# A change to a kernel

A Trainium2 kernel in Tile for eight cores. Each change is traced through the code before it is run; then its result is given, and at the end why.

## The inputs

From the reference program:

~~~python
kernel_name = 'mk_seq_preln_d2_jaxref_r8_c6674a'
~~~

The reference program's inputs, by name, type and shape, before any split over the cores:

~~~text
L0_attn_x: bfloat16 [32, 256, 128]
L0_attn_Wkqv: bfloat16 [16, 128, 264]
L0_attn_bkqv: bfloat16 [16, 264]
L0_attn_Wp: bfloat16 [128, 128]
L0_attn_bp: bfloat16 [128]
L0_ffn_gate_w: bfloat16 [16, 128]
L0_ffn_e_bias: bfloat16 [16]
L0_ffn_gate_proj: bfloat16 [16, 64, 128]
L0_ffn_up_proj: bfloat16 [16, 64, 128]
L0_ffn_down_proj: bfloat16 [16, 128, 64]
L0_ffn_shared_gate_w: bfloat16 [64, 128]
L0_ffn_shared_up_w: bfloat16 [64, 128]
L0_ffn_shared_down_w: bfloat16 [128, 64]
L1_attn_wq: bfloat16 [128, 128]
L1_attn_wk: bfloat16 [128, 128]
L1_attn_wv: bfloat16 [128, 128]
L1_attn_wo: bfloat16 [128, 128]
L1_ffn_w1: bfloat16 [128, 512]
L1_ffn_b1: bfloat16 [512]
L1_ffn_w2: bfloat16 [512, 128]
L1_ffn_b2: bfloat16 [128]
~~~

## The kernel

This version passes the check below.

~~~python
import math
from concourse import mybir
import concourse.bass as bass
dt = mybir.dt
A = mybir.AluOpType
AF = mybir.ActivationFunctionType
AX = mybir.AxisListType
BF = dt.bfloat16
F32 = dt.float32
NB = 4
NT = 2
H = 16
def input_shard_spec():
    return {"L0_attn_x": (("core_a", "core_b", "hbm"), None, None)}
def kernel(tc, ins, outs):
    nc = tc.nc
    V, S, G, T = nc.vector, nc.scalar, nc.gpsimd, nc.tensor
    out = outs[0]
    from contextlib import ExitStack
    with ExitStack() as es:
        es.enter_context(nc.allow_low_precision(reason="bf16 operands"))
        wp = es.enter_context(tc.sbuf_pool(name="w", bufs=1))
        sb = es.enter_context(tc.sbuf_pool(name="sb", bufs=2))
        ps = es.enter_context(tc.psum_pool(name="ps", bufs=1))
        def big(name="big"):
            return ps.tile([128, 1024], F32, name=name, tag="big", bufs=2)
        def qs(name="qs", dtype=F32):
            return ps.tile([128, 512 if dtype == F32 else 1024], dtype, name=name, tag="qs", bufs=2)
        def sm(name="sm", dtype=F32):
            return ps.tile([128, 512 if dtype == F32 else 1024], dtype, name=name, tag="sm", bufs=1)
        def acc(name="acc"):
            return ps.tile([128, 512], F32, name=name, tag="acc", bufs=1)
        nc.scalar.preload_act_table_set("natural_log_exp_and_others")
        x0 = wp.tile([128, NB, NT, 128], BF, name="x0")
        xin = ins["L0_attn_x"].rearrange("b (t p) d -> p b t d", p=128)
        wkqv = wp.tile([128, H, 264], BF, name="wkqv")
        wsrc = ins["L0_attn_Wkqv"].rearrange("h d e -> d h e")
        nc.sync.dma_start(out=x0[:, 0:2], in_=xin[:, 0:2])
        nc.scalar.dma_start(out=wkqv[:, 0:4], in_=wsrc[:, 0:4])
        bq = wp.tile([16, 264], BF, name="bq")
        nc.gpsimd.dma_start(out=bq[:], in_=ins["L0_attn_bkqv"][:, :])
        nc.sync.dma_start(out=wkqv[:, 4:8], in_=wsrc[:, 4:8])
        nc.sync.dma_start(out=x0[:, 2:4], in_=xin[:, 2:4])
        nc.sync.dma_start(out=wkqv[:, 8:12], in_=wsrc[:, 8:12])
        nc.sync.dma_start(out=wkqv[:, 12:16], in_=wsrc[:, 12:16])
        bvr = wp.tile([1, 128], BF, name="bvr")
        nc.sync.dma_start(out=bvr[:].rearrange("p (h e) -> p h e", e=8),
                          in_=ins["L0_attn_bkqv"][:, 256:264].unsqueeze(0))
        wpj = wp.tile([128, 128], BF, name="wpj")
        nc.sync.dma_start(out=wpj[:], in_=ins["L0_attn_Wp"][:, :])
        bpr = wp.tile([1, 128], BF, name="bpr")
        nc.sync.dma_start(out=bpr[:], in_=ins["L0_attn_bp"][:].unsqueeze(0))
        gwn = wp.tile([16, 128], BF, name="gwn")
        nc.sync.dma_start(out=gwn[:], in_=ins["L0_ffn_gate_w"][:, :])
        b1n = wp.tile([4, 128], BF, name="b1n")
        nc.sync.dma_start(out=b1n[:], in_=ins["L1_ffn_b1"].rearrange("(c p) -> c p", p=128))
        ebr = wp.tile([128, 16], BF, name="ebr")
        nc.sync.dma_start(out=ebr[:], in_=ins["L0_ffn_e_bias"][:].unsqueeze(0).to_broadcast([128, 16]))
        gpn = sb.tile([128, 8, 128], BF, name="gpn", tag="z2", bufs=3)
        nc.sync.dma_start(out=gpn[:], in_=ins["L0_ffn_gate_proj"].rearrange("(a e) i h -> (e i) a h", e=2))
        upn = sb.tile([128, 8, 128], BF, name="upn", tag="z2", bufs=3)
        nc.sync.dma_start(out=upn[:], in_=ins["L0_ffn_up_proj"].rearrange("(a e) i h -> (e i) a h", e=2))
        dpn = sb.tile([128, 16, 64], BF, name="dpn", tag="z2", bufs=3)
        nc.sync.dma_start(out=dpn[:], in_=ins["L0_ffn_down_proj"].rearrange("e h i -> h e i"))
        sgu = wp.tile([128, 128], BF, name="sgu")
        nc.sync.dma_start(out=sgu[0:64], in_=ins["L0_ffn_shared_gate_w"][:, :])
        nc.sync.dma_start(out=sgu[64:128], in_=ins["L0_ffn_shared_up_w"][:, :])
        sdn = wp.tile([128, 64], BF, name="sdn")
        nc.sync.dma_start(out=sdn[:], in_=ins["L0_ffn_shared_down_w"][:, :])
        wl1 = wp.tile([128, 4, 128], BF, name="wl1")
        for i, n in enumerate(("wq", "wk", "wv", "wo")):
            nc.sync.dma_start(out=wl1[:, i], in_=ins["L1_attn_" + n][:, :])
        w1 = wp.tile([128, 512], BF, name="w1")
        nc.sync.dma_start(out=w1[:], in_=ins["L1_ffn_w1"][:, :])
        w2 = wp.tile([128, 4, 128], BF, name="w2")
        nc.sync.dma_start(out=w2[:], in_=ins["L1_ffn_w2"].rearrange("(c p) d -> p c d", p=128))
        b2r = wp.tile([1, 128], BF, name="b2r")
        nc.sync.dma_start(out=b2r[:], in_=ins["L1_ffn_b2"][:].unsqueeze(0))
        ident = wp.tile([128, 128], BF, name="ident")
        G.memset(ident[:], 1.0)
        G.affine_select(ident[:], ident[:], pattern=[[1, 128]], compare_op=A.is_equal, fill=0.0,
                        base=0, channel_multiplier=-1)
        ones = wp.tile([1, 256], BF, name="ones")
        G.memset(ones[:], 1.0)
        mhalf = wp.tile([128, 2], F32, name="mhalf")
        G.memset(mhalf[:], -0.5)
        epsb = wp.tile([128, 1], F32, name="epsb")
        V.memset(epsb[:], 1e-5)
        warm = wp.tile([128, 512], BF, name="warm")
        V.memset(warm[:], 0.0)
        pwarm = big("pwarm")
        for i in range(9):
            T.matmul(pwarm[:, 0:512], lhsT=warm[:, 0:128], rhs=warm[:])
        def ln_stats(xt, b0, nb):
            st = sb.tile([128, nb, NT, 6], F32, name="st", bufs=4)
            mv = sb.tile([128, nb, NT, 2], F32, name="mv", bufs=4)
            for b in range(nb):
                for t in range(NT):
                    V.bn_stats(st[:, b, t], xt[:, b0 + b, t])
            for b in range(nb):
                for t in range(NT):
                    V.bn_aggr(mv[:, b, t], st[:, b, t])
            return mv
        def rstd_pool(mv):
            rs = sb.tile([128, NT], F32, name="rs", bufs=4)
            G.tensor_scalar(rs[:], mv[:, 0, :, 1], 1e-5, None, A.add)
            G.tensor_tensor(rs[:], rs[:], mhalf[:], A.pow)
            return rs
        def ln_apply(xt, b, mv, rs, xT, neng, ceng, pt):
            xh = sb.tile([128, NT, 128], BF, name="xh", bufs=3)
            if neng == "act":
                nb_ = sb.tile([128, NT], F32, name="nb_", bufs=3)
                V.scalar_tensor_tensor(nb_[:], mv[:, :, 0], -1.0, rs, A.mult, A.mult)
            for t in range(NT):
                if neng == "act":
                    S.activation(xh[:, t], xt[:, b, t], AF.Identity, bias=nb_[:, t:t + 1], scale=rs[:, t:t + 1])
                else:
                    neng.tensor_scalar(xh[:, t], xt[:, b, t], mv[:, t, 0:1], rs[:, t:t + 1], A.subtract, A.mult)
            for t in range(NT):
                T.transpose(pt[:, 128 * t:128 * t + 128], xh[:, t], ident[:])
            (S.copy if ceng == "act" else V.tensor_copy)(xT[:, 256 * b:256 * b + 256], pt[:, 0:256])
        def layernorm_T(xt, b, xT, neng=None, ceng="dve"):
            mv = ln_stats(xt, b, 1)
            rs = rstd_pool(mv)
            ln_apply(xt, b, mv[:, 0], rs[:], xT, neng or V, ceng, sm("pt", BF))
        x1T = wp.tile([128, 1024], BF, name="x1T")
        for b0 in (0, 2):
            mv = ln_stats(x0, b0, 2)
            rs = sb.tile([128, 2, NT], F32, name="rs0")
            S.activation(rs[:], mv[:, :, :, 1], AF.Ln, bias=epsb[:])
            S.activation(rs[:], rs[:], AF.Exp, scale=-0.5)
            for b in (b0, b0 + 1):
                ln_apply(x0, b, mv[:, b - b0], rs[:, b - b0], x1T, V, "act", qs("pt0", BF))
        mh = wp.tile([128, H, 128], BF, name="mh")
        qb = wp.tile([128, H], F32, name="qb")
        bqT = wp.tile([128, H], BF, name="bqT")
        pbq = qs("pbq", BF)
        T.transpose(pbq[:, 0:16], bq[:, 128:256], ident[0:16, 0:16])
        V.tensor_copy(bqT[:], pbq[:, 0:16])
        wT = sb.tile([128, H, 2, 128], BF, name="wT", tag="hp", bufs=2)
        for g in range(4):
            pw = big("pw")
            pwb = pw[:].bitcast(BF)
            for j in range(4):
                for s in range(2):
                    o = (j * 2 + s) * 128
                    T.transpose(pwb[:, o:o + 128], wkqv[:, 4 * g + j, 128 * s:128 * s + 128], ident[:])
            (V.tensor_copy if g % 2 else S.copy)(wT[:, 4 * g:4 * g + 4].rearrange("p a s d -> p (a s d)"), pwb[:, 0:1024])
            pm = big("pm")
            for j in range(4):
                h = 4 * g + j
                T.matmul(pm[:, 128 * j:128 * j + 128], lhsT=wT[:, h, 1], rhs=wT[:, h, 0])
            for j in range(4):
                h = 4 * g + j
                T.matmul(pm[:, 512 + j:513 + j], lhsT=wT[:, h, 0], rhs=bqT[:, h:h + 1])
            (S.copy if g % 2 else V.tensor_copy)(mh[:, 4 * g:4 * g + 4].rearrange("p a d -> p (a d)"), pm[:, 0:512])
            V.tensor_copy(qb[:, 4 * g:4 * g + 4], pm[:, 512:516])
        va = wp.tile([128, NB, NT, H, 9], BF, name="va")
        G.memset(va[:, :, :, :, 8:9], 1.0)
        lrec = wp.tile([128, NB, NT, H], F32, name="lrec")
        x1 = wp.tile([128, NB, NT, 128], F32, name="x1")
        x2T = wp.tile([128, 1024], BF, name="x2T")
        scale = 1.0 / math.sqrt(128.0)
        def l0_v(b):
            pv = qs("pv")
            for t in range(NT):
                tok = slice(256 * b + 128 * t, 256 * b + 128 * t + 128)
                T.matmul(pv[:, 128 * t:128 * t + 128], lhsT=x1T[:, tok], rhs=wkqv[:, :, 256:264], start=True, stop=False)
                T.matmul(pv[:, 128 * t:128 * t + 128], lhsT=ones[:, 0:128], rhs=bvr[:], start=False, stop=True)
            V.tensor_copy(va[:, b, :, :, 0:8].rearrange("p t h e -> p (t h) e"),
                          pv[:, 0:256].rearrange("p (a e) -> p a e", e=8))
        qTs = {}
        def l0_q(b, g):
            if g == 0:
                qTs[b] = sb.tile([128, H, 256], BF, name="qT", tag="qT", bufs=2)
            qT = qTs[b]
            for k in range(2):
                h0 = 4 * g + 2 * k
                pq = qs("pq")
                for j in range(2):
                    T.matmul(pq[:, 256 * j:256 * j + 256], lhsT=mh[:, h0 + j], rhs=x1T[:, 256 * b:256 * b + 256])
                if g == 3 and k == 1:
                    for j in range(2):
                        S.activation(qT[:, h0 + j], pq[:, 256 * j:256 * j + 256], AF.Identity, bias=qb[:, h0 + j:h0 + j + 1])
                else:
                    V.tensor_tensor(qT[:, h0:h0 + 2], pq[:].rearrange("p (j n) -> p j n", j=2),
                                    qb[:, h0:h0 + 2].unsqueeze(2).to_broadcast([128, 2, 256]), A.add)
        def l0_attention(b):
            qT = qTs[b]
            p0 = sb.tile([128, H, 256], BF, name="p0", tag="hp", bufs=2)
            p1 = sb.tile([128, H, 128], BF, name="p1", tag="zc", bufs=2)
            po = acc("po")
            def av(hs):
                for h in hs:
                    T.matmul(po[:, 9 * h:9 * h + 9], lhsT=p0[:, h, 0:128], rhs=va[:, b, 0, h], start=(h == 0), stop=False)
                    o = 144 + 9 * h
                    T.matmul(po[:, o:o + 9], lhsT=p0[:, h, 128:256], rhs=va[:, b, 0, h], start=False, stop=False)
                    T.matmul(po[:, o:o + 9], lhsT=p1[:, h], rhs=va[:, b, 1, h], start=False, stop=(h == H - 1))
            for g in range(4):
                pS = big("pS")
                for k in range(2):
                    h0 = 4 * g + 2 * k
                    T.matmul(pS[:, 512 * k:512 * k + 512], lhsT=x1T[:, 256 * b:256 * b + 128], rhs=qT[:, h0:h0 + 2, :])
                S.activation(p0[:, 4 * g:4 * g + 4].rearrange("p a n -> p (a n)"), pS[:], AF.Exp, scale=scale)
                G.affine_select(p0[:, 4 * g:4 * g + 4, 0:128], p0[:, 4 * g:4 * g + 4, 0:128],
                                pattern=[[0, 4], [1, 128]], compare_op=A.is_ge, fill=0.0, base=0, channel_multiplier=-1)
                if g % 2 == 1:
                    h0 = 4 * (g - 1)
                    pS = big("pS1")
                    for k in range(2):
                        T.matmul(pS[:, 512 * k:512 * k + 512], lhsT=x1T[:, 256 * b + 128:256 * b + 256],
                                 rhs=qT[:, h0 + 4 * k:h0 + 4 * k + 4, 128:256])
                    S.activation(p1[:, h0:h0 + 8].rearrange("p a n -> p (a n)"), pS[:], AF.Exp, scale=scale)
                    G.affine_select(p1[:, h0:h0 + 8], p1[:, h0:h0 + 8],
                                    pattern=[[0, 8], [1, 128]], compare_op=A.is_ge, fill=0.0, base=0, channel_multiplier=-1)
                if b + 1 < NB:
                    if g == 0:
                        l0_v(b + 1)
                    l0_q(b + 1, g)
                if g == 2:
                    av(range(0, 8))
            av(range(8, 16))
            po4 = po[:, 0:288].rearrange("p (a e) -> p a e", e=9)
            lr = lrec[:, b].rearrange("p t h -> p (t h)")
            V.reciprocal(lr, po4[:, :, 8])
            sa = sb.tile([128, NT, 128], BF, name="sa")
            V.tensor_tensor(sa[:].rearrange("p t (h e) -> p (t h) e", e=8), po4[:, :, 0:8],
                            lr.unsqueeze(2).to_broadcast([128, 32, 8]), A.mult)
            proj_residual(sa, b, wpj, bpr, x0, x1)
            layernorm_T(x1, b, x2T, V)
        def proj_residual(sa, b, w, brow, xi, xo):
            pt = sm("ptp", BF)
            for t in range(NT):
                T.transpose(pt[:, 128 * t:128 * t + 128], sa[:, t], ident[:])
            saT = sb.tile([128, 256], BF, name="saT")
            V.tensor_copy(saT[:], pt[:, 0:256])
            pp = sm("pp")
            for t in range(NT):
                o = pp[:, 128 * t:128 * t + 128]
                T.matmul(o, lhsT=saT[:, 128 * t:128 * t + 128], rhs=w, start=True, stop=brow is None)
                if brow is not None:
                    T.matmul(o, lhsT=ones[:, 0:128], rhs=brow[:], start=False, stop=True)
            V.tensor_tensor(xo[:, b].rearrange("p t d -> p (t d)"), xi[:, b].rearrange("p t d -> p (t d)"), pp[:, 0:256], A.add)
        tri4 = wp.tile([128, 4, 4], F32, name="tri4")
        V.memset(tri4[:], 0.0)
        for g in range(1, 4):
            V.memset(tri4[:, g, 0:g], 1.0)
        zfill = wp.tile([128, 16], F32, name="zfill")
        for e in range(16):
            V.memset(zfill[:, e:e + 1], -1e-30 * (e + 1))
        selp = wp.tile([16, 8, 2, 64], BF, name="selp")
        G.memset(selp[:], 1.0)
        G.affine_select(selp[:].rearrange("p a j i -> p (a j) i"), selp[:].rearrange("p a j i -> p (a j) i"),
                        pattern=[[1, 16], [0, 64]], compare_op=A.is_equal, fill=0.0, base=0, channel_multiplier=-1)
        bdm = wp.tile([128, 4, 9], F32, name="bdm")
        V.memset(bdm[:], 0.0)
        for j in range(4):
            V.memset(bdm[32 * j:32 * j + 32, j, :], 1.0)
        wTt = wp.tile([16, 1024], BF, name="wTt")
        gwT = wp.tile([128, 16], BF, name="gwT")
        def router(c):
            NT = 4
            pl = sm("pl")
            for t in range(NT):
                T.matmul(pl[:, 16 * t:16 * t + 16], lhsT=x2T[:, 512 * c + 128 * t:512 * c + 128 * t + 128], rhs=gwT[:])
            sc = sb.tile([128, NT, 16], F32, name="sc")
            f = lambda a: a[:].rearrange("p t e -> p (t e)")
            S.activation(f(sc), pl[:, 0:64], AF.Exp, scale=-1.0)
            V.tensor_scalar(f(sc), f(sc), 1.0, None, A.add)
            V.reciprocal(f(sc), f(sc))
            ch = sb.tile([128, NT, 16], F32, name="ch")
            V.tensor_tensor(ch[:], sc[:], ebr[:].unsqueeze(1).to_broadcast([128, NT, 16]), A.add)
            c4 = ch[:].rearrange("p t (g j k) -> p (t g) j k", j=2, k=2)
            hi = sb.tile([128, 16, 2], F32, name="hi")
            lo = sb.tile([128, 16, 2], F32, name="lo")
            V.tensor_tensor(hi[:], c4[:, :, :, 0], c4[:, :, :, 1], A.max)
            V.tensor_tensor(lo[:], c4[:, :, :, 0], c4[:, :, :, 1], A.min)
            t1 = sb.tile([128, 3, 16], F32, name="t1")
            V.tensor_tensor(t1[:, 0], hi[:, :, 0], hi[:, :, 1], A.max)
            V.tensor_tensor(t1[:, 1], hi[:, :, 0], hi[:, :, 1], A.min)
            V.tensor_tensor(t1[:, 2], lo[:, :, 0], lo[:, :, 1], A.max)
            V.tensor_tensor(t1[:, 1], t1[:, 1], t1[:, 2], A.max)
            gs = sb.tile([128, NT, 4], F32, name="gs")
            V.tensor_tensor(gs[:].rearrange("p t g -> p (t g)"), t1[:, 0], t1[:, 1], A.add)
            cm = sb.tile([128, NT, 4, 4], F32, name="cm")
            ce = sb.tile([128, NT, 4, 4], F32, name="ce")
            mine = gs[:].unsqueeze(3).to_broadcast([128, NT, 4, 4])
            other = gs[:].unsqueeze(2).to_broadcast([128, NT, 4, 4])
            V.tensor_tensor(cm[:], other, mine, A.is_gt)
            V.tensor_tensor(ce[:], other, mine, A.is_equal)
            V.tensor_tensor(ce[:], ce[:], tri4[:].unsqueeze(1).to_broadcast([128, NT, 4, 4]), A.mult)
            V.tensor_tensor(cm[:], cm[:], ce[:], A.add)
            rk = sb.tile([128, NT, 4], F32, name="rk")
            V.tensor_reduce(rk[:].rearrange("p t g -> p (t g)"), cm[:].rearrange("p t g k -> p (t g) k"), AX.X, A.add)
            gm = sb.tile([128, NT, 4], dt.uint32, name="gm")
            V.tensor_scalar(gm[:], rk[:], 2.0, None, A.is_lt)
            tp = sb.tile([128, NT, 16], F32, name="tp")
            V.tensor_copy(tp[:], zfill[:].unsqueeze(1).to_broadcast([128, NT, 16]))
            gmf = sb.tile([128, NT, 16], dt.uint32, name="gmf")
            V.tensor_copy(gmf[:].rearrange("p t (g k) -> p (t g) k", k=4),
                          gm[:].rearrange("p t g -> p (t g)").unsqueeze(2).to_broadcast([128, 16, 4]))
            V.copy_predicated(f(tp), f(gmf), f(ch))
            m8 = sb.tile([128, NT, 8], F32, name="m8")
            rp = sb.tile([128, NT, 16], F32, name="rp")
            for t in range(NT):
                V.max(m8[:, t], tp[:, t])
            V.tensor_copy(m8[:, :, 4:8], m8[:, :, 0:1].to_broadcast([128, NT, 4]))
            wr = sb.tile([128, NT, 16], F32, name="wr")
            for t in range(NT):
                q8 = sb.tile([128, 16], F32, name="q8", bufs=4)
                V.match_replace(out=q8[:], in_to_replace=m8[:, t], in_values=tp[:, t], imm_value=1e30)
                V.tensor_scalar(rp[:, t], q8[:], 1e29, None, A.is_ge)
            V.tensor_tensor(f(wr), f(sc), f(rp), A.mult)
            sm_ = sb.tile([128, NT], F32, name="sm_")
            V.tensor_reduce(sm_[:], wr[:], AX.X, A.add)
            V.tensor_scalar(sm_[:], sm_[:], 1e-20, None, A.add)
            V.reciprocal(sm_[:], sm_[:])
            V.tensor_scalar(sm_[:], sm_[:], 2.5, None, A.mult)
            wb = sb.tile([128, NT, 16], BF, name="wb")
            V.tensor_tensor(wb[:], wr[:], sm_[:].unsqueeze(2).to_broadcast([128, NT, 16]), A.mult)
            pt = sm("ptw", BF)
            for t in range(NT):
                T.transpose(pt[0:16, 128 * t:128 * t + 128], wb[:, t], ident[:])
            S.copy(wTt[:, 512 * c:512 * c + 512], pt[0:16, 0:512])
        guT = wp.tile([128, 2, 8, 128], BF, name="guT")
        sguT = wp.tile([128, 128], BF, name="sguT")
        dT = wp.tile([128, 8, 128], BF, name="dT")
        sdT = wp.tile([64, 128], BF, name="sdT")
        wl1T = wp.tile([128, 4, 128], BF, name="wl1T")
        b1T = wp.tile([128, 4], F32, name="b1T")
        def prep_router():
            pt = sm("ptg", BF)
            T.transpose(pt[:, 0:16], gwn[:], ident[0:16, 0:16])
            T.transpose(pt[:, 16:20], b1n[:], ident[0:4, 0:4])
            V.tensor_copy(gwT[:], pt[:, 0:16])
            V.tensor_copy(b1T[:], pt[:, 16:20])
        def prep_moe():
            for s, src in ((0, gpn), (1, upn)):
                pt = qs("ptm", BF)
                for a in range(8):
                    T.transpose(pt[:, 128 * a:128 * a + 128], src[:, a], ident[:])
                V.tensor_copy(guT[:, s].rearrange("p a d -> p (a d)"), pt[:])
            pt = qs("ptm", BF)
            for a in range(8):
                T.transpose(pt[:, 128 * a:128 * a + 128], dpn[:, 2 * a:2 * a + 2].rearrange("p e i -> p (e i)"), ident[:])
            V.tensor_copy(dT[:].rearrange("p a d -> p (a d)"), pt[:])
            pt = qs("ptm", BF)
            T.transpose(pt[:, 0:128], sgu[:], ident[:])
            T.transpose(pt[0:64, 128:256], sdn[:], ident[:])
            for i in range(4):
                T.transpose(pt[:, 256 + 128 * i:384 + 128 * i], wl1[:, i], ident[:])
            V.tensor_copy(sguT[:], pt[:, 0:128])
            V.tensor_copy(sdT[:], pt[0:64, 128:256])
            V.tensor_copy(wl1T[:].rearrange("p a d -> p (a d)"), pt[:, 256:768])
        x2 = wp.tile([128, NB, NT, 128], F32, name="x2")
        x3T = wp.tile([128, 1024], BF, name="x3T")
        def moe(c, filler=None):
            tok = slice(512 * c, 512 * c + 512)
            hT = sb.tile([128, 9, 512], BF, name="hT", tag="hp", bufs=2)
            wbs = sb.tile([128, 8, 512], BF, name="wbs", tag="qT", bufs=2)
            for a in (8, 0, 1, 2, 3, 4, 5, 6, 7):
                pg = big("pg")
                n = 128 if a < 8 else 64
                if a < 8:
                    T.matmul(pg[:, 0:512], lhsT=guT[:, 0, a], rhs=x2T[:, tok])
                    T.matmul(pg[:, 512:1024], lhsT=guT[:, 1, a], rhs=x2T[:, tok])
                else:
                    T.matmul(pg[0:64, 0:512], lhsT=sguT[:, 0:64], rhs=x2T[:, tok])
                    T.matmul(pg[0:64, 512:1024], lhsT=sguT[:, 64:128], rhs=x2T[:, tok])
                sg = sb.tile([128, 512], BF, name="sg", bufs=4)
                S.activation(sg[0:n], pg[0:n, 0:512], AF.Silu)
                if a < 8:
                    pw = qs("pwb")
                    T.matmul(pw[:], lhsT=selp[:, a].rearrange("p j i -> p (j i)"), rhs=wTt[:, tok])
                    S.copy(wbs[:, a], pw[:])
                    h1 = sb.tile([128, 512], BF, name="h1", bufs=4)
                    V.tensor_tensor(h1[:], sg[:], pg[:, 512:1024], A.mult)
                    (G if a % 2 == 0 and a < 7 else V).tensor_tensor(hT[:, a], h1[:], wbs[:, a], A.mult)
                else:
                    V.tensor_tensor(hT[0:64, a], sg[0:64], pg[0:64, 512:1024], A.mult)
                if filler is not None:
                    filler()
            for bb in range(2):
                b = 2 * c + bb
                py = acc("py")
                for t in range(NT):
                    o = py[:, 128 * t:128 * t + 128]
                    tt = slice(256 * bb + 128 * t, 256 * bb + 128 * t + 128)
                    T.matmul(o, lhsT=hT[0:64, 8, tt], rhs=sdT[:], start=True, stop=False)
                    for a in range(8):
                        T.matmul(o, lhsT=hT[:, a, tt], rhs=dT[:, a], start=False, stop=(a == 7))
                V.tensor_tensor(x2[:, b].rearrange("p t d -> p (t d)"), x1[:, b].rearrange("p t d -> p (t d)"), py[:, 0:256], A.add)
                layernorm_T(x2, b, x3T, "act", "act")
        call = wp.tile([128, NB, NT, 32], F32, name="call")
        fq = [wp.tile([128, NT, 16, 32], BF, name=f"fq{i}") for i in range(2)]
        fk = [wp.tile([128, NT, 16, 32], BF, name=f"fk{i}") for i in range(2)]
        for i in range(2):
            G.memset(fq[i][:, :, :, 15:32], 0.0)
            G.memset(fk[i][:, :, :, 15:32], 0.0)
            G.memset(fq[i][:, :, :, 14:15], 1.0)
            G.memset(fk[i][:, :, :, 14:15], 1.0)
        v9 = wp.tile([128, NB, NT, H, 9], BF, name="v9")
        nv9 = wp.tile([128, NB, NT, H, 9], BF, name="nv9")
        G.memset(v9[:, :, :, :, 8:9], 1.0)
        G.memset(nv9[:, :, :, :, 8:9], -1.0)
        lrec1 = wp.tile([128, NB, NT, H], F32, name="lrec1")
        fqT = wp.tile([128, NB, 4, 256], BF, name="fqT")
        fkT = wp.tile([128, NB, 4, 256], BF, name="fkT")
        gbd = wp.tile([128, NB, 4, 36], BF, name="gbd")
        x3 = wp.tile([128, NB, NT, 128], F32, name="x3")
        x4T = wp.tile([128, 1024], BF, name="x4T")
        def l1_features_gen(b):
            Fq, Fk = fq[b % 2], fk[b % 2]
            pqkv = big("pqkv")
            p3 = pqkv[:].rearrange("p (t c) -> p t c", t=NT)
            for t in range(NT):
                T.matmul(p3[:, t, 0:384], lhsT=x3T[:, 256 * b + 128 * t:256 * b + 128 * t + 128],
                         rhs=wl1T[:, 0:3].rearrange("p a d -> p (a d)"))
            vv = p3[:, :, 256:384].rearrange("p t (h e) -> p t h e", e=8)
            V.tensor_copy(v9[:, b, :, :, 0:8], vv)
            V.tensor_scalar(nv9[:, b, :, :, 0:8], vv, -1.0, None, A.mult)
            sq = sb.tile([128, NT, 32, 8], F32, name="sq", tag="sq", bufs=2)
            S.activation(sq[:].rearrange("p t h e -> p t (h e)"), p3[:, :, 0:256], AF.Square)
            yield
            n2 = sb.tile([128, NT, 32], F32, name="n2")
            V.tensor_reduce(n2[:].rearrange("p t h -> p (t h)"), sq[:].rearrange("p t h e -> p (t h) e"), AX.X, A.add)
            c = call[:, b]
            V.tensor_scalar(c, n2[:], -1.0, 1.0, A.mult, A.add)
            al = sb.tile([128, NT, 32], F32, name="al")
            V.reciprocal(al[:], c)
            yield
            qh = sb.tile([128, NT, 32, 8], BF, name="qh")
            V.tensor_tensor(qh[:], p3[:, :, 0:256].rearrange("p t (h e) -> p t h e", e=8),
                            al[:].unsqueeze(3).to_broadcast([128, NT, 32, 8]), A.mult)
            G.tensor_copy(Fq[:, :, :, 0:8], qh[:, :, 0:16])
            G.tensor_scalar(Fk[:, :, :, 0:8], qh[:, :, 16:32], -4.0, 0.0, A.mult, A.add)
            sq2 = sb.tile([128, NT, 32, 8], F32, name="sq2", tag="sq", bufs=2)
            G.tensor_tensor(sq2[:], qh[:], qh[:], A.mult)
            V.tensor_reduce(n2[:].rearrange("p t h -> p (t h)"), sq2[:].rearrange("p t h e -> p (t h) e"), AX.X, A.add)
            yield
            aa = sb.tile([128, NT, 32, 2], F32, name="aa")
            V.tensor_tensor(aa[:, :, 0:16, 0], n2[:, :, 0:16], c[:, :, 0:16], A.mult)
            V.tensor_copy(aa[:, :, 0:16, 1], al[:, :, 0:16])
            V.scalar_tensor_tensor(aa[:, :, 16:32, 1], n2[:, :, 16:32], 2.0, c[:, :, 16:32], A.mult, A.mult)
            V.tensor_scalar(aa[:, :, 16:32, 0], al[:, :, 16:32], 2.0, None, A.mult)
            hb = sb.tile([128, NT, 32, 2], BF, name="hb")
            lb = sb.tile([128, NT, 32, 2], BF, name="lb")
            V.tensor_copy(hb[:], aa[:])
            V.tensor_tensor(lb[:], aa[:], hb[:], A.subtract)
            for k in range(2):
                G.tensor_copy(Fq[:, :, :, 8 + 3 * k:11 + 3 * k:2], hb[:, :, 0:16, k:k + 1].to_broadcast([128, NT, 16, 2]))
                G.tensor_copy(Fk[:, :, :, 8 + 3 * k:10 + 3 * k], hb[:, :, 16:32, k:k + 1].to_broadcast([128, NT, 16, 2]))
            G.tensor_copy(Fq[:, :, :, 9:13:3], lb[:, :, 0:16])
            G.tensor_copy(Fk[:, :, :, 10:14:3], lb[:, :, 16:32])
            for F, FT in ((Fq, fqT), (Fk, fkT)):
                yield
                pt = qs("ptf", BF)
                for g in range(4):
                    for t in range(NT):
                        T.transpose(pt[:, 256 * g + 128 * t:256 * g + 128 * t + 128],
                                    F[:, t, 4 * g:4 * g + 4].rearrange("p h r -> p (h r)"), ident[:])
                (V.tensor_copy if F is Fq else S.copy)(FT[:, b].rearrange("p g n -> p (g n)"), pt[:])
            yield
            pg = qs("pgb")
            for g in range(4):
                for t in range(NT):
                    T.matmul(pg[:, 36 * g:36 * g + 36], lhsT=Fk[:, t, 4 * g:4 * g + 4].rearrange("p h r -> p (h r)"),
                             rhs=v9[:, b, t, 4 * g:4 * g + 4].rearrange("p h e -> p (h e)"), start=(t == 0), stop=(t == 1))
            V.tensor_tensor(gbd[:, b], pg[:, 0:144].rearrange("p (g c) -> p g c", g=4),
                            bdm[:].rearrange("p j e -> p (j e)").unsqueeze(1).to_broadcast([128, 4, 36]), A.mult)
        unit = [0]
        def l1_attention(b, filler):
            po = acc("po1")
            for g in range(4):
                for t in range(NT):
                    T.matmul(po[:, 144 * t + 36 * g:144 * t + 36 * g + 36], lhsT=fqT[:, b, g, 128 * t:128 * t + 128],
                             rhs=gbd[:, b, g], start=(g == 0 and t == 0), stop=False)
            def av(hp, tT):
                for k in range(2):
                    h = 2 * hp + k
                    for t in range(NT):
                        for m in range(NT):
                            T.matmul(po[:, 144 * t + 9 * h:144 * t + 9 * h + 9], lhsT=tT[:, k, m, 128 * t:128 * t + 128],
                                     rhs=nv9[:, b, m, h], start=False, stop=(h == H - 1 and t == 1 and m == 1))
            pend = []
            for hp in range(8):
                pz = big("pz")
                for k in range(2):
                    h = 2 * hp + k
                    g, j = h // 4, h % 4
                    for m in range(NT):
                        T.matmul(pz[:, 512 * k + 256 * m:512 * k + 256 * m + 256],
                                 lhsT=fkT[32 * j:32 * j + 32, b, g, 128 * m:128 * m + 128],
                                 rhs=fqT[32 * j:32 * j + 32, b, g, :])
                tT = sb.tile([128, 2, NT, 256], BF, name="tT", bufs=4)
                tt = tT[:].rearrange("p h m n -> p (h m n)")
                u = unit[0]
                unit[0] += 1
                kind = (2, 0, 2, 0, 2, 0, 2, 1)[u % 8]
                if kind == 0:
                    z2 = sb.tile([128, 1024], F32, name="z2", tag="z2", bufs=3)
                    S.activation(z2[:], pz[:], AF.Square)
                    S.activation(tt, z2[:], AF.Sqrt, bias=neg1[:])
                elif kind == 1:
                    u_ = sb.tile([128, 1024], BF, name="u_", bufs=2)
                    V.tensor_scalar(u_[:], pz[:], -1.0, 0.0, A.add, A.max)
                    y_ = sb.tile([128, 1024], BF, name="y_", bufs=2)
                    V.tensor_scalar(y_[:], u_[:], 2.0, None, A.add)
                    z2 = sb.tile([128, 1024], BF, name="z2", tag="z2", bufs=3)
                    V.tensor_tensor(z2[:], y_[:], u_[:], A.mult)
                    S.activation(tt, z2[:], AF.Sqrt, bias=tiny[:])
                else:
                    zc = sb.tile([128, 1024], F32, name="zc", tag="zc", bufs=2)
                    V.tensor_scalar(zc[:], pz[:], 1.0, None, A.max)
                    z2 = sb.tile([128, 1024], F32, name="z2", tag="z2", bufs=3)
                    G.tensor_tensor(z2[:], zc[:], zc[:], A.mult)
                    S.activation(tt, z2[:], AF.Sqrt, bias=neg1[:])
                pend.append((hp, tT))
                if len(pend) > 2:
                    av(*pend.pop(0))
                filler()
            for p in pend:
                av(*p)
            po4 = po[:, 0:288].rearrange("p (a e) -> p a e", e=9)
            lr = lrec1[:, b].rearrange("p t h -> p (t h)")
            V.reciprocal(lr, po4[:, :, 8])
            sa = sb.tile([128, NT, 128], BF, name="sa")
            V.tensor_tensor(sa[:].rearrange("p t (h e) -> p (t h) e", e=8), po4[:, :, 0:8],
                            lr.unsqueeze(2).to_broadcast([128, 32, 8]), A.mult)
            return sa
        def l1_post_gen(b, sa):
            proj_residual(sa, b, wl1T[:, 3], None, x2, x3)
            yield
            layernorm_T(x3, b, x4T, "act", "act")
            yield
            yield from ffn_gen(b)
        neg1 = wp.tile([128, 1], F32, name="neg1")
        V.memset(neg1[:], -1.0 + 1e-6)
        tiny = wp.tile([128, 1], F32, name="tiny")
        V.memset(tiny[:], 1e-6)
        yo = wp.tile([128, NB, NT * 128], BF, name="yo")
        every = wp.tile([128, NB, 8, NT * 128], BF, name="every")
        def ffn_gen(b):
            tb = slice(256 * b, 256 * b + 256)
            rT = sb.tile([128, 4, 256], BF, name="rT")
            ph2 = [qs("ph"), qs("ph")]
            for c in range(4):
                T.matmul(ph2[c // 2][:, 256 * (c % 2):256 * (c % 2) + 256], lhsT=w1[:, 128 * c:128 * c + 128], rhs=x4T[:, tb])
            for c in range(4):
                if c % 2:
                    S.activation(rT[:, c], ph2[c // 2][:, 256 * (c % 2):256 * (c % 2) + 256], AF.Relu, bias=b1T[:, c:c + 1])
                else:
                    V.tensor_scalar(rT[:, c], ph2[c // 2][:, 256 * (c % 2):256 * (c % 2) + 256], b1T[:, c:c + 1], 0.0, A.add, A.max)
            yield
            py = qs("py2")
            for t in range(NT):
                o = py[:, 128 * t:128 * t + 128]
                for c in range(4):
                    T.matmul(o, lhsT=rT[:, c, 128 * t:128 * t + 128], rhs=w2[:, c], start=(c == 0), stop=False)
                T.matmul(o, lhsT=ones[:, 0:128], rhs=b2r[:], start=False, stop=True)
            V.tensor_tensor(yo[:, b], x3[:, b].rearrange("p t d -> p (t d)"), py[:, 0:256], A.add)
        prep_router()
        l0_v(0)
        for g in range(4):
            l0_q(0, g)
        for b in range(NB):
            l0_attention(b)
            if b % 2 == 1:
                router(b // 2)
            if b == 0:
                prep_moe()
        fgen = {b: l1_features_gen(b) for b in range(NB)}
        def step(gens):
            def run():
                while gens:
                    try:
                        next(gens[0])
                        return
                    except StopIteration:
                        gens.pop(0)
            return run
        def drain(gens):
            for g in gens:
                for _ in g:
                    pass
        moe(0)
        moe(1, step([fgen[0]]))
        drain([fgen[0]])
        od = out.rearrange("(r b) (t p) d -> p b r t d", b=NB, p=128)
        with tc.collective(replica_groups=[list(range(8))], shared_outs=[every[:]], sems=NB) as cc:
            post = []
            send = []
            for b in range(NB):
                gens = post + ([fgen[b + 1]] if b + 1 < NB else [])
                sa = l1_attention(b, step(gens))
                drain(gens)
                if b > 0:
                    cc.remote_dma_broadcast_einops(every[:, b - 1], yo[:, b - 1], remote_sem=cc.sems[b - 1], repeat="R p f -> S p R f")
                post = [l1_post_gen(b, sa)]
            drain(post)
            cc.remote_dma_broadcast_einops(every[:, NB - 1], yo[:, NB - 1], remote_sem=cc.sems[NB - 1], repeat="R p f -> S p R f")
            for b in range(NB):
                cc.wait_inc(cc.sems[b], 16, acquire=[every[:, b]])
                for t in range(NT):
                    nc.sync.dma_start(out=od[:, b, :, t], in_=every[:, b, :, 128 * t:128 * t + 128])
~~~

## The check

Each version is built for the chip and then run in the instruction-level simulator with its race detector on. The run must end, and the outputs must be finite and agree with the reference within bounds. A version can fail by a data race, a semaphore race, a deadlock, NaN or inf, wrong values, a read of memory that it has not written, or a refusal by the build. The simulator fills memory that was never written with NaN and refuses most reads of bytes that still belong to an earlier tile. Tile gives a tile its slot at its first write; tiles of one tag take their slots in the order in which the code first writes them, while other ready work may be reordered; a deadlock over slots is found when the kernel is built.

## Change 1, to the kernel above

~~~diff
--- before.py
+++ after.py
@@ -33,7 +33,7 @@
         nc.scalar.preload_act_table_set("natural_log_exp_and_others")
         x0 = wp.tile([128, NB, NT, 128], BF, name="x0")
         xin = ins["L0_attn_x"].rearrange("b (t p) d -> p b t d", p=128)
-        wkqv = wp.tile([128, H, 264], BF, name="wkqv")
+        wkqv = sb.tile([128, H, 264], BF, name="wkqv", tag="hp", bufs=2)
         wsrc = ins["L0_attn_Wkqv"].rearrange("h d e -> d h e")
         nc.sync.dma_start(out=x0[:, 0:2], in_=xin[:, 0:2])
         nc.scalar.dma_start(out=wkqv[:, 0:4], in_=wsrc[:, 0:4])
@@ -155,6 +155,8 @@
                 T.matmul(pm[:, 512 + j:513 + j], lhsT=wT[:, h, 0], rhs=bqT[:, h:h + 1])
             (S.copy if g % 2 else V.tensor_copy)(mh[:, 4 * g:4 * g + 4].rearrange("p a d -> p (a d)"), pm[:, 0:512])
             V.tensor_copy(qb[:, 4 * g:4 * g + 4], pm[:, 512:516])
+        wv0 = wp.tile([128, H, 8], BF, name="wv0")
+        G.tensor_copy(wv0[:], wkqv[:, :, 256:264])
         va = wp.tile([128, NB, NT, H, 9], BF, name="va")
         G.memset(va[:, :, :, :, 8:9], 1.0)
         lrec = wp.tile([128, NB, NT, H], F32, name="lrec")
@@ -165,7 +167,7 @@
             pv = qs("pv")
             for t in range(NT):
                 tok = slice(256 * b + 128 * t, 256 * b + 128 * t + 128)
-                T.matmul(pv[:, 128 * t:128 * t + 128], lhsT=x1T[:, tok], rhs=wkqv[:, :, 256:264], start=True, stop=False)
+                T.matmul(pv[:, 128 * t:128 * t + 128], lhsT=x1T[:, tok], rhs=wv0[:].rearrange("p h e -> p (h e)"), start=True, stop=False)
                 T.matmul(pv[:, 128 * t:128 * t + 128], lhsT=ones[:, 0:128], rhs=bvr[:], start=False, stop=True)
             V.tensor_copy(va[:, b, :, :, 0:8].rearrange("p t h e -> p (t h) e"),
                           pv[:, 0:256].rearrange("p (a e) -> p a e", e=8))
@@ -220,6 +222,8 @@
                 if g == 2:
                     av(range(0, 8))
             av(range(8, 16))
+            l0_finish(b, po)
+        def l0_finish(b, po):
             po4 = po[:, 0:288].rearrange("p (a e) -> p a e", e=9)
             lr = lrec[:, b].rearrange("p t h -> p (t h)")
             V.reciprocal(lr, po4[:, :, 8])
@@ -521,6 +525,8 @@
                 filler()
             for p in pend:
                 av(*p)
+            return l1_norm(b, po)
+        def l1_norm(b, po):
             po4 = po[:, 0:288].rearrange("p (a e) -> p a e", e=9)
             lr = lrec1[:, b].rearrange("p t h -> p (t h)")
             V.reciprocal(lr, po4[:, :, 8])
@@ -528,19 +534,19 @@
             V.tensor_tensor(sa[:].rearrange("p t (h e) -> p (t h) e", e=8), po4[:, :, 0:8],
                             lr.unsqueeze(2).to_broadcast([128, 32, 8]), A.mult)
             return sa
-        def l1_post_gen(b, sa):
+        def l1_post_gen(b, sa, dst):
             proj_residual(sa, b, wl1T[:, 3], None, x2, x3)
             yield
             layernorm_T(x3, b, x4T, "act", "act")
             yield
-            yield from ffn_gen(b)
+            yield from ffn_gen(b, dst)
         neg1 = wp.tile([128, 1], F32, name="neg1")
         V.memset(neg1[:], -1.0 + 1e-6)
         tiny = wp.tile([128, 1], F32, name="tiny")
         V.memset(tiny[:], 1e-6)
         yo = wp.tile([128, NB, NT * 128], BF, name="yo")
         every = wp.tile([128, NB, 8, NT * 128], BF, name="every")
-        def ffn_gen(b):
+        def ffn_gen(b, dst):
             tb = slice(256 * b, 256 * b + 256)
             rT = sb.tile([128, 4, 256], BF, name="rT")
             ph2 = [qs("ph"), qs("ph")]
@@ -558,7 +564,133 @@
                 for c in range(4):
                     T.matmul(o, lhsT=rT[:, c, 128 * t:128 * t + 128], rhs=w2[:, c], start=(c == 0), stop=False)
                 T.matmul(o, lhsT=ones[:, 0:128], rhs=b2r[:], start=False, stop=True)
-            V.tensor_tensor(yo[:, b], x3[:, b].rearrange("p t d -> p (t d)"), py[:, 0:256], A.add)
+            V.tensor_tensor(dst[:, b], x3[:, b].rearrange("p t d -> p (t d)"), py[:, 0:256], A.add)
+        yf = wp.tile([128, NB, NT * 128], BF, name="yf")
+        G.memset(yf[:], 0.0)
+        onesq = wp.tile([128, 128], BF, name="onesq")
+        G.memset(onesq[:], 1.0)
+        bad = wp.tile([128, 1], dt.int32, name="bad")
+        def guard():
+            okm = sb.tile([128, 768], BF, name="okm", tag="sq", bufs=2)
+            l_ = lrec[:].rearrange("p b t h -> p (b t h)")
+            c_ = call[:].rearrange("p b t h -> p (b t h)")
+            G.tensor_scalar(okm[:, 0:128], l_, 1e-30, 1.0, A.is_ge, A.mult)
+            G.tensor_scalar(okm[:, 128:256], l_, 1e30, 1.0, A.is_le, A.mult)
+            G.tensor_scalar(okm[:, 256:512], c_, -1.0, 1.0, A.is_le, A.mult)
+            G.tensor_scalar(okm[:, 512:768], c_, -1e6, 1.0, A.is_ge, A.mult)
+            pk = qs("pk")
+            T.matmul(pk[:, 0:384], lhsT=onesq[:], rhs=okm[:, 0:384], start=True, stop=False)
+            T.matmul(pk[:, 0:384], lhsT=onesq[:], rhs=okm[:, 384:768], start=False, stop=True)
+            cnt = sb.tile([128, 1], F32, name="cnt")
+            V.tensor_reduce(cnt[:], pk[:, 0:384], AX.X, A.add)
+            V.tensor_scalar(bad[:], cnt[:], 128.0 * 768.0 - 0.5, None, A.is_lt)
+            return nc.values_load(bad[0:1, 0:1], min_val=0, max_val=1)
+        def l0_safe(b):
+            for g in range(4):
+                l0_q(b, g)
+            qT = qTs[b]
+            po = acc("po")
+            for t in range(NT):
+                for h in range(H):
+                    pS = qs("pSs")
+                    T.matmul(pS[:, 0:256], lhsT=qT[:, h, 128 * t:128 * t + 128], rhs=x1T[:, 256 * b:256 * b + 256])
+                    s_ = sb.tile([128, 256], F32, name="s_", tag="sq", bufs=2)
+                    S.copy(s_[:], pS[:, 0:256])
+                    G.affine_select(s_[:], s_[:], pattern=[[-1, 256]], compare_op=A.is_ge, fill=-3e38,
+                                    base=128 * t, channel_multiplier=1)
+                    nm = sb.tile([128, 1], F32, name="nm")
+                    V.tensor_reduce(nm[:], s_[:], AX.X, A.max)
+                    V.tensor_scalar(nm[:], nm[:], -scale, None, A.mult)
+                    pr = sb.tile([128, 256], BF, name="pr", tag="saT")
+                    S.activation(pr[:], s_[:], AF.Exp, scale=scale, bias=nm[:])
+                    av_rows(po, t, h, pr, va[:, b])
+            l0_finish(b, po)
+        def av_rows(po, t, h, pr, v):
+            pt = sm("pts", BF)
+            for m in range(NT):
+                T.transpose(pt[:, 128 * m:128 * m + 128], pr[:, 128 * m:128 * m + 128], ident[:])
+            pT = sb.tile([128, 256], BF, name="pT", tag="sa")
+            V.tensor_copy(pT[:], pt[:, 0:256])
+            o = 144 * t + 9 * h
+            for m in range(NT):
+                T.matmul(po[:, o:o + 9], lhsT=pT[:, 128 * m:128 * m + 128], rhs=v[:, m, h],
+                         start=(t == 0 and h == 0 and m == 0), stop=(t == 1 and h == H - 1 and m == 1))
+        def l1_safe(b, identf, selc):
+            pqkv = big("pqkv")
+            p3 = pqkv[:].rearrange("p (t c) -> p t c", t=NT)
+            for t in range(NT):
+                T.matmul(p3[:, t, 0:384], lhsT=x3T[:, 256 * b + 128 * t:256 * b + 128 * t + 128],
+                         rhs=wl1T[:, 0:3].rearrange("p a d -> p (a d)"))
+            V.tensor_copy(v9[:, b, :, :, 0:8], p3[:, :, 256:384].rearrange("p t (h e) -> p t h e", e=8))
+            n2 = sb.tile([128, NT, 32], F32, name="n2")
+            c = sb.tile([128, NT, 32], F32, name="al")
+            FT = []
+            for k in range(2):
+                F = sb.tile([128, NT, 16, 32], F32, name="Fs", tag="zc", bufs=2)
+                V.memset(F[:].rearrange("p t h r -> p (t h r)"), 0.0)
+                qk = p3[:, :, 128 * k:128 * k + 128].rearrange("p t (h e) -> p t h e", e=8)
+                sq = sb.tile([128, NT, 16, 8], F32, name="sqs", tag="sq", bufs=2)
+                V.tensor_copy(F[:, :, :, 0:8], qk)
+                V.tensor_tensor(sq[:], F[:, :, :, 0:8], F[:, :, :, 0:8], A.mult)
+                n_ = n2[:, :, 16 * k:16 * k + 16]
+                for t in range(NT):
+                    V.tensor_reduce(n2[:, t, 16 * k:16 * k + 16], sq[:, t], AX.X, A.add)
+                V.tensor_scalar(c[:, :, 16 * k:16 * k + 16], n_, -1.0, 1.0, A.mult, A.add)
+                V.memset(F[:, :, :, 8 + (1 - k):9 + (1 - k)], 1.0)
+                V.tensor_copy(F[:, :, :, 8 + k:9 + k], n_.unsqueeze(3))
+                if k == 1:
+                    V.tensor_scalar(F[:, :, :, 0:8], F[:, :, :, 0:8], -2.0, None, A.mult)
+                    V.tensor_copy(F[:, :, :, 10:11], c[:, :, 16:32].unsqueeze(3))
+                fT = sb.tile([128, 4, 256], F32, name="fTs", tag="z2", bufs=3)
+                for g in range(4):
+                    pt = sm("ptf")
+                    for t in range(NT):
+                        T.transpose(pt[:, 128 * t:128 * t + 128], F[:, t, 4 * g:4 * g + 4].rearrange("p h r -> p (h r)"), identf)
+                    S.copy(fT[:, g], pt[:, 0:256])
+                FT.append(fT)
+            fqs, fks = FT
+            po = acc("po1")
+            for t in range(NT):
+                for h in range(H):
+                    g, j = h // 4, h % 4
+                    r = slice(32 * j, 32 * j + 32)
+                    pz = qs("pzs")
+                    T.matmul(pz[:, 0:256], lhsT=fqs[r, g, 128 * t:128 * t + 128], rhs=fks[r, g])
+                    T.matmul(pz[:, 256:512], lhsT=selc[r], rhs=fks[r, g])
+                    ds = sb.tile([128, 256], F32, name="ds", tag="sg", bufs=4)
+                    V.tensor_scalar(ds[:], pz[:, 256:512], c[:, t, h:h + 1], 1e-6, A.mult, A.max)
+                    V.reciprocal(ds[:], ds[:])
+                    rs = sb.tile([128, 256], F32, name="rss", tag="h1", bufs=4)
+                    V.tensor_tensor(ds[:], ds[:], pz[:, 0:256], A.mult)
+                    V.tensor_scalar(ds[:], ds[:], 0.0, None, A.max)
+                    S.activation(rs[:], ds[:], AF.Sqrt)
+                    V.tensor_scalar(ds[:], ds[:], 1.0, None, A.add)
+                    S.activation(ds[:], ds[:], AF.Sqrt)
+                    V.tensor_tensor(rs[:], rs[:], ds[:], A.add)
+                    nm = sb.tile([128, 1], F32, name="nm")
+                    V.tensor_reduce(nm[:], rs[:], AX.X, A.min)
+                    V.reciprocal(rs[:], rs[:])
+                    V.tensor_scalar(rs[:], rs[:], nm[:], None, A.mult)
+                    pr = sb.tile([128, 256], BF, name="pr", tag="saT")
+                    V.tensor_tensor(pr[:], rs[:], rs[:], A.mult)
+                    av_rows(po, t, h, pr, v9[:, b])
+            return l1_norm(b, po)
+        def fallback():
+            identf = sb.tile([128, 128], F32, name="identf", tag="qh")
+            V.tensor_copy(identf[:], ident[:])
+            selc = sb.tile([128, 128], F32, name="selc", tag="qh")
+            G.memset(selc[:], 0.0)
+            for j in range(4):
+                G.affine_select(selc[:], selc[:], pattern=[[0, 128]], compare_op=A.not_equal, fill=1.0,
+                                base=-(32 * j + 10), channel_multiplier=1)
+            for b in range(NB):
+                l0_safe(b)
+            for c in range(2):
+                router(c)
+                moe(c)
+            for b in range(NB):
+                sa = l1_safe(b, identf[:], selc)
+                drain([l1_post_gen(b, sa, yf)])
         prep_router()
         l0_v(0)
         for g in range(4):
@@ -589,16 +721,24 @@
         od = out.rearrange("(r b) (t p) d -> p b r t d", b=NB, p=128)
         with tc.collective(replica_groups=[list(range(8))], shared_outs=[every[:]], sems=NB) as cc:
             post = []
-            send = []
+            def send(b):
+                V.copy_predicated(yo[:, b], bad[:].bitcast(dt.uint32).to_broadcast([128, 256]), yf[:, b])
+                cc.remote_dma_broadcast_einops(every[:, b], yo[:, b], remote_sem=cc.sems[b], repeat="R p f -> S p R f")
             for b in range(NB):
                 gens = post + ([fgen[b + 1]] if b + 1 < NB else [])
                 sa = l1_attention(b, step(gens))
                 drain(gens)
-                if b > 0:
-                    cc.remote_dma_broadcast_einops(every[:, b - 1], yo[:, b - 1], remote_sem=cc.sems[b - 1], repeat="R p f -> S p R f")
-                post = [l1_post_gen(b, sa)]
+                post = [l1_post_gen(b, sa, yo)]
+                if b == NB - 2:
+                    next(post[0])
+                    with tc.If(guard() > 0):
+                        fallback()
+                    for bb in range(NB - 2):
+                        send(bb)
+                elif b == NB - 1:
+                    send(b - 1)
             drain(post)
-            cc.remote_dma_broadcast_einops(every[:, NB - 1], yo[:, NB - 1], remote_sem=cc.sems[NB - 1], repeat="R p f -> S p R f")
+            send(NB - 1)
             for b in range(NB):
                 cc.wait_inc(cc.sems[b], 16, acquire=[every[:, b]])
                 for t in range(NT):
~~~

### Trace

1. The hunks in order.
 - `wkqv` leaves pool `w` for tag `hp` (bufs=2).
 - New `wv0` [128,16,8] is copied by GpSimd from `wkqv[:, :, 256:264]`, and `l0_v` reads `wv0`.
 - `l0_finish` and `l1_norm` are split out of the attention bodies.
 - `l1_post_gen` and `ffn_gen` take `dst`.
 - New `yf`, `onesq`, `bad`; `guard`, `l0_safe`, `av_rows`, `l1_safe`, `fallback`. They use tags sq, saT, sa, zc, z2, sg, h1, qh and PSUM tags qs, sm, big, acc.
 - The collective section gains `send(b)` with a predicated copy, a `tc.If`, and later sends for b=0 and b=1.

2. Slots of `hp`: first writes come as `wkqv`, `wT`, `p0`(b=0), `p0`(b=1), and so on. Does `p0`(0) take slot 0 while `wkqv` is needed? Its readers are the transposes of the g loop and `G.tensor_copy(wv0[:], wkqv[:, :, 256:264])`. All precede `p0` in the code and none depends on `p0`. `l0_v(1)`, issued inside `l0_attention(0)`, now reads `wv0`, so no reader of `wkqv` waits behind `p0`. No cycle. `wv0` is fully written before `l0_v(0)`, its 16x8 columns flattening to 128, as the old slice did.

3. Sizes per partition. `wkqv` is 16*264*2 = 8448 B, under the tag's 9216 B set by `hT`. New tiles in `w`: `yf` 2048, `onesq` 256, `wv0` 256, `bad` 4, against 8448 released. Reused tags:
 - sq: 2048 against 1536 (`okm`) and 1024.
 - zc: 4096 against `Fs` 2*16*32*4 = 4096.
 - z2: 4096 against `fTs` 4096.
 - sg and h1: 1024 against 1024.
 - qh: 1024 against 512.
 - saT and sa: 512 against 512.
 Use falls.

4. Is everything `guard` reads written by then? It runs at b=2, after `drain(gens)` with gens = post(1) + fgen[3]. `call[:, 3]` is therefore written, as is every `lrec[:, b]`. Widths: `lrec` is 4*2*16 = 128 columns, `call` is 4*2*32 = 256. `okm` columns 0:128, 128:256, 256:512 and 512:768 are covered without a gap.

5. The count: two matmuls of 384 columns accumulate into one bank, the first with start=True. Each column is at most 256, and the total of 128*768 = 98304 is exact in fp32. `bad` is 1 when the count is below 98303.5. `onesq` has 128 columns, so all partitions of `pk` and thus of `bad` are written. GpSimd touches only SBUF here; VectorE reads the PSUM tile.

6. Would the test send good inputs down the slow path? It asks `call` to be at most -1 and at least -1e6. The kernel's kind 0 squares z without a clamp, so the passing version already needs z of one sign, which fits norms all beyond 1 but does not prove norms squared of at least 2. If one fails, `fallback` runs and its values matter, so it is followed too.

7. Tiles alive across the `If`. `next(post[0])` runs `proj_residual` for b=2, so `sa`, `saT`, `ptp` and `pp` have their last readers before the block. `po1` ended in `l1_norm`. All feature generators are drained, so qh, sq, n2, al, big and qs hold nothing. No slot waited for inside the block is held by a reader placed after it.

8. Slots inside the block. `l0_safe` holds acc (1) and rotates qs and sm; `av_rows` transposes to sm and copies out at once. `l1_safe` holds one of two big slots through both k trips, two of three z2 slots for `fqs` and `fks`, and `identf` plus `selc` fill both qh slots, but nothing else in `fallback` asks for qh. For the next b, the first `fTs` takes the third slot and the second waits for the previous `fqs`, whose readers are finished by earlier work. `moe` uses hp and qT after the `l0_safe` reads. `ffn_gen` takes two qs for `ph` and then a third after they are read. No wait loop appears.

9. Values in `fallback`. `Fq` holds q, nq at 8, 1 at 9. `Fk` holds -2k, 1 at 8, nk at 9, c at 10. The product is nq + nk - 2qk. `selc` has ones at rows 32j+10, so its matmul broadcasts c_k. With x the ratio, the weight 1/(sqrt x + sqrt(x+1))^2 is scaled by the square of the row minimum, which normalisation removes. `l1_norm` reads column 8 of `v9`, whose ones were set by GpSimd memset and never overwritten. `l0_safe` masks with key index at most 128t + p, as `base=128 * t, channel_multiplier=1`, pattern -1, states. Max subtraction with -3e38 stays finite.

10. PSUM rules in `av_rows`: start=True only for t=0, h=0, m=0, and all others add to or overwrite cleared columns of the one bank. The Trainium skill's PSUM page says a first matmul clears the bank's bits, and later groups on disjoint columns then overwrite; that is the case here. In `pz` the two groups are each one matmul, so the second clearing loses nothing. Both use one row group per tile.

11. Does the block spoil later fast work? It rewrites `x1`, `x2T`, `x2`, `x3T`, `x3`, `x4T`, `v9`, `lrec1`. `l1_attention(3)` reads `fqT`, `fkT`, `gbd`, `nv9`, none of them rewritten. When the block runs, `yo` is replaced by `yf` anyway; when it does not, nothing changes. `yf` is set to zero beforehand, so the predicated copy never reads unwritten bytes.

12. `send`: `yo[:, b]` is [128, 256] since NT=2 in this scope (the 4 is local to `router`), matching the mask broadcast to [128, 256]. The mask is uint32 over bf16 data, where the passing call uses uint32 over fp32. The Trainium skill does not say that sizes must match. `bad` is written in `guard` before the first `send`.

13. Order of sends: `yo[:, 0]` is finished while b=1 runs, `yo[:, 1]` by the drain at b=2. Both are sent at b=2; send(2) follows the drain at b=3, and send(3) follows `drain(post)`. Each block has exactly one broadcast on `cc.sems[b]`, and `wait_inc(cc.sems[b], 16, ...)` is unchanged. Cores that differ in `bad` still send the same four.

14. Weighing: no fault follows from the printed lines. The riskiest new accesses are the reuse of `wkqv`'s slot by `p0`, closed by the `wv0` copy, and the pool reuse inside the `If`, closed by `next(post[0])` and the earlier drain. What remains is legality of the mixed-width predicated copy and of a branch within the collective. The forecast is a pass.

Verdict before the run: it passes the check (chance of passing: 72 in 100).

### Result

The version passed the check.

## Why change 1 passed

A near version deadlocked:

~~~text
concourse.bass_interp.DeadlockException: Deadlock detected!
Tile pT_2463 (needed by I-2396, BassTileConditionalBlock from kernel.py::732) is waiting for a slot of tag 'sa' of pool 'sb' (bufs=2); only 1 of that tag's slots is held (by sa_2349), but this control-flow block can't start until as many are free as its body uses.
If the tiles on a line above must be live at the same time, raise bufs= for their tag or give some of them another tag.
Core 0, ins I-9383, InstCopyPredicated from kernel.py::725 deadlocked waiting for instruction I-6538, InstTensorTensor from kernel.py::567 to complete in instruction I-9383
[cut]
~~~

From that version to this one:

~~~diff
--- before.py
+++ after.py
@@ -729,5 +729,7 @@
                 sa = l1_attention(b, step(gens))
                 drain(gens)
+                post = [l1_post_gen(b, sa, yo)]
                 if b == NB - 2:
+                    next(post[0])
                     with tc.If(guard() > 0):
                         fallback()
@@ -736,5 +738,4 @@
                 elif b == NB - 1:
                     send(b - 1)
-                post = [l1_post_gen(b, sa, yo)]
             drain(post)
             send(NB - 1)
~~~

The easiest place to break was tag `sa` (bufs=2) around `with tc.If(guard() > 0):`. `l1_norm` fills an `sa` tile for b=2, and its only reader is the transpose loop in `proj_residual`, which `l1_post_gen` runs before its first `yield`. The arm needs the same tag: `av_rows` takes `pT` with `tag="sa"`, and `l0_finish` and `l1_norm` take `sa` again.

In this version `post = [l1_post_gen(b, sa, yo)]` and `next(post[0])` stand before the `If`. The transposes that read `sa` are therefore issued first and its slot can be released.

The near version built the generator only after the `if`/`elif`, so nothing read `sa` for b=2 until the following trip, after the block. Its message says so: `pT_2463` waits for tag `sa`, one slot is held by `sa_2349`, which must be the b=2 tile since every earlier `sa` tile has its reader before the block, and the block "can't start until as many are free as its body uses". The stuck `InstCopyPredicated` is likely downstream of that wait. The rule comes from the message: a conditional block needs all the slots its body uses before it starts, so a tile that the body does not use, and whose read cannot come before the block, stops it when it holds one of those slots.

On a chip. No chip run of this version is shown, and a pass in the simulator leaves that open.

The trace in hindsight. The forecast was right, and step 7 decided it: "`next(post[0])` runs `proj_residual` for b=2, so `sa`, `saT`, `ptp` and `pp` have their last readers before the block". The near version fails on exactly that tile. No step that the forecast rests on proved false. Step 9 misnames one read: `l1_norm` reads column 8 of `po4`, which `av_rows` forms from the ones column of `v9`. Step 11's list of rewritten tiles leaves out `lrec` and `wTt`, which no later fast work reads. Recounts agree: 16*264*2 = 8448, 384*256 = 98304, `Fs` 4096, `fTs` 4096. Step 8 never lists `sa` or `saT` among the arm's slots, though `pT`, `pr` and the later `sa` and `saT` tiles use them; step 7 carries that point. The pass settles step 14's doubts for this checker: the uint32 mask over bf16 data and the branch inside the collective were both accepted. Whether `bad` is ever 1 on a run is not printed, so the arm's values in step 9 rest on the code.

To carry over. When a change puts pool tiles inside a `tc.If` arm, list each tag the arm uses and check that every earlier tile of that tag which the arm does not itself use has its last reader before the block, including readers delayed in a generator not yet advanced, or that as many slots stay free as the arm uses.
